# A change to a kernel

A Trainium2 kernel in Tile for eight cores. Each change is traced through the code before it is run; then its result is given, and at the end why.

## The reference

~~~python
import numpy as np
import jax
import jax.numpy as jnp
def _softmax(x, axis=-1):
    return jax.nn.softmax(x, axis=axis)
def _gelu(x):
    return jax.nn.gelu(x, approximate=True)
def _silu(x):
    return jax.nn.silu(x)
def _sigmoid(x):
    return jax.nn.sigmoid(x)
def _layernorm(x, axis=-1, eps=1e-05):
    m = jnp.mean(x, axis=axis, keepdims=True)
    v = jnp.var(x, axis=axis, keepdims=True)
    return (x - m) / jnp.sqrt(v + eps)
def _scatter_add(tgt, idx, src, axis=0):
    return tgt.at[idx].add(src)
def _segment_sum(src, seg, n):
    return jax.ops.segment_sum(src, seg, n)
kernel_name = 'mk_adaln_d1_jaxref_r4_e0b12a'
def setup_float32(seed: int=0):
    np.random.seed(seed)
    _w = jnp.asarray
    def _L0_attn_setup():
        import jax, jax.numpy as jnp
        import numpy as np
        key = jax.random.key(0)
        k1, k2, k3 = jax.random.split(key, 3)
        N, S, D = (8, 512, 256)
        x = jax.random.normal(k1, (N, S, D), dtype=jnp.float32)
        std = np.sqrt(2.0 / D).astype(np.float32)
        w_lhs = jax.random.normal(k2, (1, 1, D), dtype=jnp.float32) * std
        w_rhs = jax.random.normal(k3, (1, 1, D), dtype=jnp.float32) * std
        return {'x': x, 'w_lhs': w_lhs, 'w_rhs': w_rhs}
    _L0_attn_in = _L0_attn_setup()
    def _L0_ffn_setup():
        import jax, jax.numpy as jnp
        import numpy as np
        HIDDEN = 256
        INTER = 1024
        key = jax.random.key(0)
        k1, k2, k3, k4, k5 = jax.random.split(key, 5)
        hidden_states = jax.random.normal(k1, (4, 512, HIDDEN), dtype=jnp.float32)
        W1 = jax.random.normal(k2, (HIDDEN, INTER), dtype=jnp.float32) * (1.0 / np.sqrt(HIDDEN))
        b1 = jax.random.normal(k3, (INTER,), dtype=jnp.float32) * 0.02
        W2 = jax.random.normal(k4, (INTER, HIDDEN), dtype=jnp.float32) * (1.0 / np.sqrt(INTER))
        b2 = jax.random.normal(k5, (HIDDEN,), dtype=jnp.float32) * 0.02
        return {'hidden_states': hidden_states, 'W1': W1, 'b1': b1, 'W2': W2, 'b2': b2}
    _L0_ffn_in = _L0_ffn_setup()
    _L0_c = _w((lambda *s: np.random.randn(*s).astype(np.float32) * 0.05)(8, 256))
    _L0_wmod = _w((lambda *s: np.random.randn(*s).astype(np.float32) * 0.05)(256, 6 * 256) * 256 ** (-0.5))
    _d = {'L0_attn_x': _L0_attn_in['x'], 'L0_attn_w_lhs': _L0_attn_in['w_lhs'], 'L0_attn_w_rhs': _L0_attn_in['w_rhs'], 'L0_ffn_W1': _L0_ffn_in['W1'], 'L0_ffn_b1': _L0_ffn_in['b1'], 'L0_ffn_W2': _L0_ffn_in['W2'], 'L0_ffn_b2': _L0_ffn_in['b2'], 'L0_c': _L0_c, 'L0_wmod': _L0_wmod}
    _x0 = _d['L0_attn_x']
    _d['L0_attn_x'] = jax.random.normal(jax.random.fold_in(jax.random.key(0), 1), (8, 1024, 256), dtype=_x0.dtype)
    del _x0
    return _d
def reference_float32(L0_attn_x, L0_attn_w_lhs, L0_attn_w_rhs, L0_ffn_W1, L0_ffn_b1, L0_ffn_W2, L0_ffn_b2, L0_c, L0_wmod):
    def _L0_attn_ref(x, w_lhs, w_rhs):
        import jax, jax.numpy as jnp
        import numpy as np
        lhs = x * w_lhs
        rhs = x * w_rhs
        scores = jnp.einsum('nsd,ntd->nst', lhs, rhs)
        attn = jax.nn.softmax(scores, axis=2)
        return jnp.einsum('nst,ntd->nsd', attn, x)
    def _L0_ffn_ref(hidden_states, W1, b1, W2, b2):
        import jax, jax.numpy as jnp
        import numpy as np
        HIDDEN = 256
        INTER = 1024
        h = jax.nn.relu(jnp.einsum('bsh,hi->bsi', hidden_states, W1) + b1)
        return jnp.einsum('bsi,ih->bsh', h, W2) + b2
    x = L0_attn_x
    mod = (_silu(L0_c) @ L0_wmod).reshape(L0_c.shape[0], 6, 1, -1)
    sa, ca, ga, sb, cb, gb = (mod[:, 0], mod[:, 1], mod[:, 2], mod[:, 3], mod[:, 4], mod[:, 5])
    ga = (2 * (ga >= 0) - 1) * jnp.maximum(jnp.abs(ga), 0.25)
    gb = (2 * (gb >= 0) - 1) * jnp.maximum(jnp.abs(gb), 0.25)
    h = _layernorm(x, axis=-1) * (1 + ca) + sa
    x = x + ga * _L0_attn_ref(h, L0_attn_w_lhs, L0_attn_w_rhs)
    h = _layernorm(x, axis=-1) * (1 + cb) + sb
    x = x + gb * _L0_ffn_ref(h, L0_ffn_W1, L0_ffn_b1, L0_ffn_W2, L0_ffn_b2)
    return x
_drawn_inputs = setup_float32
def setup_float32(seed=0):
    import zlib
    import numpy as np
    out = dict(_drawn_inputs(seed))
    spreads = {}
    factors = {'L0_attn_w_lhs': 8.0, 'L0_attn_w_rhs': 8.0, 'L0_ffn_b1': 8.0, 'L0_ffn_b2': 8.0}
    for name, (base, spread) in spreads.items():
        noise = np.random.default_rng([zlib.crc32(name.encode()), seed]).standard_normal(out[name].shape)
        drawn = base * np.exp(spread * noise) if base else spread * noise
        out[name] = jnp.asarray(drawn.astype(out[name].dtype))
    for name, factor in factors.items():
        out[name] = (out[name] * factor).astype(out[name].dtype)
    return out
def setup_inputs():
    return {k: jnp.asarray(v).astype(jnp.bfloat16) for k, v in setup_float32(0).items()}
def reference(**inputs):
    out = reference_float32(**{k: v.astype(jnp.float32) for k, v in inputs.items()})
    return jax.tree.map(lambda v: v.astype(jnp.bfloat16), out)
~~~

## The kernel

This version passes the check below. Lines that stand in the diff are not repeated here, as marked.

~~~python
from concourse import bass, mybir
from concourse.libnrt import PhysicalAddress, logical_to_physical_core_id, get_dma_mask_from_physical
from concourse.masks import make_identity
ET = mybir.EngineType
ALU = mybir.AluOpType
ACT = mybir.ActivationFunctionType
AX = mybir.AxisListType
BF = mybir.dt.bfloat16
F32 = mybir.dt.float32
def input_shard_spec():
    return {"L0_attn_x": (("core_a", "core_b", "hbm"), None, None),
            "L0_c": (("core_a", "core_b", "hbm"), None)}
def gather_to_rank0(tc, cc, srcs, slots, ov):
    nc = tc.nc
    for arm in tc.SwitchCoreId(engines=[ET.Pool, ET.SP], n=256):
        base = arm.logical - arm.logical % 8
        r = arm.logical % 8
        node = arm.pa.node_id
        root = PhysicalAddress.from_phys(logical_to_physical_core_id(base, node), node)
        if r == 0:
            cc.wait_entry_barrier(synchronizes=[])
            total = 0
            for q in range(1, 8):
                total += bin(get_dma_mask_from_physical(logical_to_physical_core_id(base + q, node), root.phys)).count("1")
            for j in range(len(srcs)):
                nc.sync.dma_start(out=ov[:, 0, j, :], in_=srcs[j][:])
                cc.wait_inc(cc.sems[j], total, acquire=[slots[j][:]])
                nc.sync.dma_start(out=ov[:, 1:8, j, :], in_=slots[j][:, 1:8, :])
        else:
            mask = get_dma_mask_from_physical(arm.pa.phys, root.phys)
            for j in range(len(srcs)):
                cc.remote_dma(slots[j][:, r, :], srcs[j][:], remote_sem=cc.sems[j],
                              pid=root.pnc, routing_id=root.rid, dma_engine_mask=mask)
def kernel(tc, ins, outs):
# ... lines 35 to 46 stand in the diff
        res = [cp.tile([128, 256], BF, name=f"res{j}") for j in range(NB)]
        with tc.collective(replica_groups=[list(range(8))], shared_outs=[e[:] for e in slots], sems=NB) as cc:
            with tc.manual_schedule(engines={ET.PE, ET.Activation, ET.DVE, ET.Pool, ET.SP}):
                cT = cp.tile([128, 2], BF, name="cT")
# ... lines 51 to 71 stand in the diff
                zero = cp.tile([128, 512], BF, name="zero")
                nc.vector.memset(zero[:], 0.0)
                ident = cp.tile([128, 128], BF, name="ident")
                make_identity(nc, ident[:])
                eps = cp.tile([128, 1], F32, name="eps")
                nc.vector.memset(eps[:], 1e-5)
                one = cp.tile([128, 1], F32, name="one")
# ... lines 79 to 101 stand in the diff
                    nc.scalar.activation(out=rs[q][:], in_=rs[q][:], func=ACT.Exp, scale=-0.5)
                u = cp.tile([128, 2], F32, name="u")
                ua = cp.tile([128, 2], F32, name="ua")
# ... lines 105 to 111 stand in the diff
                nc.scalar.activation(out=th[:], in_=th[:], func=ACT.Exp, scale=-1.0)
                nc.gpsimd.tensor_tensor(out=u[:], in0=wlr[:, 0, :], in1=wlr[:, 1, :], op=ALU.mult)
                nc.gpsimd.tensor_scalar(out=sgn[:], in0=u[:], scalar1=0.0, scalar2=2.0, op0=ALU.is_ge, op1=ALU.mult)
                nc.gpsimd.tensor_tensor(out=sc[:], in0=th[:], in1=cT[:], op=ALU.mult)
# ... lines 116 to 134 stand in the diff
                stats(2, 3)
                rstd(1)
                nc.scalar.activation(out=ua[:], in_=ua[:], func=ACT.Ln)
                nc.scalar.activation(out=ua[:], in_=ua[:], func=ACT.Exp, scale=0.5)
                pm = columns(0)
                normalise(0)
# ... lines 141 to 148 stand in the diff
                nb = [cp.tile([128, 1], F32, name=f"nb{h}") for h in range(2)]
                def transposes(h):
                    pts = [psT.tile([128, 512], BF, name=f"ptx{h}{k}", tag="t") for k in range(2)]
                    for j in range(4):
                        for k in range(2):
                            nc.tensor.transpose(pts[k][:, j * 128:(j + 1) * 128], xn[h * 4 + j][:, k * 128:(k + 1) * 128], ident[:])
# ... lines 155 to 292 stand in the diff
                x2 = [cp.tile([128, 256], BF, name=f"x2{i}") for i in range(NB)]
                s2 = [cp.tile([128, 6], F32, name=f"s2{i}") for i in range(NB)]
                lc = cp.tile([128, NB], F32, name="lc")
                rl = cp.tile([128, NB], F32, name="rl")
                m2 = cp.tile([128, NB, 2], F32, name="m2")
# ... lines 298 to 307 stand in the diff
                        nc.vector.tensor_scalar(out=lc[:, i:i + 1], in0=po[i][:, 256:257], scalar1=1e-37, scalar2=None, op0=ALU.max)
                    nc.vector.reciprocal(out=rl[:, pair[0]:pair[1] + 1], in_=lc[:, pair[0]:pair[1] + 1])
                    after_sums()
                    for i in pair:
                        nc.vector.scalar_tensor_tensor(out=row256(x1, i), in0=po[i][:, 0:256], scalar=rl[:, i:i + 1], in1=row256(xg, i),
                                                       op0=ALU.mult, op1=ALU.add)
                        if i == pair[0]:
                            after_first()
                    for i in pair:
                        nc.vector.bn_stats(out=s2[i][:], in_=row256(x1, i))
# ... lines 318 to 324 stand in the diff
                    nc.scalar.activation(out=r2[:, sl], in_=r2[:, sl], func=ACT.Exp, scale=-0.5)
                def centre(g):
                    for i in (2 * g, 2 * g + 1):
                        nc.vector.tensor_scalar(out=x2[i][:], in0=row256(x1, i), scalar1=m2[:, i, 0:1], scalar2=r2[:, i:i + 1],
                                                op0=ALU.subtract, op1=ALU.mult)
                def turn(g):
                    p2 = psT.tile([128, 2, 256], BF, name=f"p2{g}", tag="t")
                    for k in range(2):
                        for q in range(2):
# ... lines 334 to 350 stand in the diff
                        nc.tensor.matmul(pf[:], lhsT=hs[g][:, n, q * 128:(q + 1) * 128], rhs=w2g[:, n, :], start=(n == 0), stop=(n == 7))
                def finish(i, pf):
                    nc.vector.tensor_tensor(out=res[i][:], in0=pf[:], in1=row256(xb, i), op=ALU.add)
                def ffn2(i):
                    pf = psV.tile([128, 256], F32, name=f"pf{i}", tag="v")
                    ffn2_into(i, pf)
                    finish(i, pf)
                okb = cp.tile([128, NB], BF, name="okb")
                col1 = cp.tile([128, 1], BF, name="col1")
                nc.gpsimd.memset(col1[:], 1.0)
                count = cp.tile([1, 1], mybir.dt.int32, name="count")
                def in_range():
                    nc.vector.tensor_scalar(out=okb[:], in0=lc[:], scalar1=0.5e-32 * VSCALE, scalar2=okC[:], op0=ALU.is_ge, op1=ALU.mult)
                def tally():
                    pk = psT.tile([1, NB], F32, name="pk", tag="t")
                    nc.tensor.matmul(pk[:], lhsT=col1[:], rhs=okb[:], start=True, stop=True)
                    return pk
                def report(pk):
                    with nc.allow_low_precision(reason="a count of at most 1024"):
                        nc.vector.tensor_reduce(out=count[:], in_=pk[:], axis=AX.X, op=ALU.add)
                def true_max():
# ... lines 372 to 388 stand in the diff
                        PT = wp.tile([128, NB, 128], BF, name="PT")
# ... lines 390 to 396 stand in the diff
                        nc.vector.scalar_tensor_tensor(out=xq[:], in0=pq[:, 0:256], scalar=rq[:], in1=xg[:, c256], op0=ALU.mult, op1=ALU.add)
                        sq = wp.tile([128, 6], F32, name="sq")
                        nc.vector.bn_stats(out=sq[:], in_=xq[:])
                        mq = wp.tile([128, 2], F32, name="mq")
                        nc.vector.bn_aggr(out=mq[:], in_=sq[:])
                        rr = wp.tile([128, 1], F32, name="rr")
                        nc.scalar.activation(out=rr[:], in_=mq[:, 1:2], func=ACT.Ln, bias=eps[:])
# ... lines 404 to 410 stand in the diff
                        pz = psT.tile([128, 2, 128], BF, name="pz", tag="t")
                        for k in range(2):
# ... lines 413 to 419 stand in the diff
                scales(0)
                attend(2)
                attend(3)
                residual(1)
                scales(1)
                centre(0)
                attend(4)
                attend(5)
                turn(0)
                residual(2)
                scales(2)
                centre(1)
                attend(6)
                attend(7)
                ffn1(0, range(0, 4), "AAAA")
                pk = []
                residual(3, after_sums=lambda: (in_range(), pk.append(tally())), after_first=lambda: report(pk[0]))
                ffn1(0, range(4, 6), "AA")
                turn(1)
                ffn1(0, range(6, 8), "DD")
                scales(3)
                pf01 = [psV.tile([128, 256], F32, name=f"pf{i}", tag="v") for i in range(2)]
                for i in range(2):
                    ffn2_into(i, pf01[i])
                good = nc.values_load(count[0:1, 0:1], min_val=0, max_val=1024)
                with tc.If(good < 1024):
                    true_max()
                    ffn1(0, range(8), "ADADADAD")
                    for i in range(2):
                        ffn2_into(i, pf01[i])
                centre(2)
                finish(0, pf01[0])
                finish(1, pf01[1])
                centre(3)
                turn(2)
                for g in range(1, 4):
                    ffn1(g, range(0, 4), "ADAD")
                    if g == 1:
                        turn(3)
                    ffn1(g, range(4, 8), "ADAD")
                    ffn2(2 * g)
                    ffn2(2 * g + 1)
            gather_to_rank0(tc, cc, res, slots, ov)
~~~

## The check

Each version is built for the chip and then run in the instruction-level simulator with its race detector on. The run must end, and the outputs must be finite and agree with the reference within bounds. A version can fail by a data race, a semaphore race, a deadlock, NaN or inf, wrong values, a read of memory that it has not written, or a refusal by the build. The simulator fills memory that was never written with NaN and refuses most reads of bytes that still belong to an earlier tile. Tile gives a tile its slot at its first write; tiles of one tag take their slots in the order in which the code first writes them, while other ready work may be reordered; a deadlock over slots is found when the kernel is built. The race detector takes semaphore waits and drains, with what follows from them, as order. Queue order serves between TensorE's matmuls and transposes, except in the row-tile case below; on another engine it does not order a compute instruction's write after an earlier compute instruction's read, whatever the distance. It also counts as data races, when nothing orders them, two engines on one PSUM bank and 32-partition quadrant, reads included; two matmuls from different row tiles of one tiling mode into one bank and quadrant; and two Pool instructions in which different Q7 cores both read or both write the same 16 partitions, the cores being counted from each operand's start partition. A wait on an engine's compute instruction covers its earlier compute instructions. Most reads of SBUF or PSUM bytes last written under another tensor's name are refused, padding included.

## Change 1, to the kernel above

~~~diff
--- before.py
+++ after.py
@@ -35,12 +35,12 @@
     nc = tc.nc
     x, out = ins["L0_attn_x"], outs[0]
     NB = 8
-    TOP, SHIFT, VSCALE = 84.0, 70.0, 2.0 ** -10
+    TOP, SHIFT, VSCALE = 84.0, 78.0, 2.0 ** -10
     ov = out[:, :, :].rearrange("r (p j) d -> p r j d", j=NB)
     xv = x[0, :, :].rearrange("(p j) d -> p j d", j=NB)
     with tc.sbuf_pool(name="const", bufs=1) as cp, \
             tc.sbuf_pool(name="work", bufs=2) as wp, \
-            tc.psum_pool(name="psA", bufs=4) as psA, \
+            tc.psum_pool(name="psA", bufs=2) as psA, \
             tc.psum_pool(name="psV", bufs=2) as psV, \
             tc.psum_pool(name="psT", bufs=2) as psT:
         slots = [cp.tile([128, 8, 256], BF, name=f"ev{j}") for j in range(NB)]
@@ -51,21 +51,22 @@
                 wlr = cp.tile([128, 2, 2], BF, name="wlr")
                 nc.scalar.dma_start(out=cT[:], in_=ins["L0_c"][0, :].rearrange("(k p) -> p k", p=128))
                 nc.scalar.preload_act_table_set("natural_log_exp_and_others")
-                xa = [cp.tile([128, 4, 256], BF, name=f"xa{h}") for h in range(2)]
+                xa = cp.tile([128, 8, 256], BF, name="xa")
                 wm = [cp.tile([128, 2, 512], BF, name=f"wm{h}") for h in range(3)]
                 wmv = ins["L0_wmod"][:, :].rearrange("(k p) n -> p k n", p=128)
                 w1 = cp.tile([128, 2, 1024], BF, name="w1")
                 w2 = cp.tile([128, 8, 256], BF, name="w2")
                 b1 = cp.tile([128, 8], BF, name="b1")
-                b2r = cp.tile([1, 256], BF, name="b2r")
-                nc.sync.dma_start(out=xa[0][:], in_=xv[:, 0:4, :])
+                b2 = cp.tile([128, 2], BF, name="b2")
+                nc.sync.dma_start(out=xa[:, 0:2, :], in_=xv[:, 0:2, :])
+                nc.sync.dma_start(out=xa[:, 2:4, :], in_=xv[:, 2:4, :])
                 nc.sync.dma_start(out=wlr[:, 0, :], in_=ins["L0_attn_w_lhs"][0, 0, :].rearrange("(k p) -> p k", p=128))
                 nc.sync.dma_start(out=wlr[:, 1, :], in_=ins["L0_attn_w_rhs"][0, 0, :].rearrange("(k p) -> p k", p=128))
                 nc.sync.dma_start(out=wm[0][:], in_=wmv[:, :, 0:512])
-                nc.sync.dma_start(out=xa[1][:], in_=xv[:, 4:8, :])
+                nc.sync.dma_start(out=xa[:, 4:8, :], in_=xv[:, 4:8, :])
                 nc.sync.dma_start(out=wm[1][:], in_=wmv[:, :, 512:1024])
                 nc.sync.dma_start(out=wm[2][:], in_=wmv[:, :, 1024:1536])
-                nc.sync.dma_start(out=b2r[:], in_=ins["L0_ffn_b2"][:].rearrange("(o d) -> o d", o=1))
+                nc.sync.dma_start(out=b2[:], in_=ins["L0_ffn_b2"][:].rearrange("(k p) -> p k", p=128))
                 nc.sync.dma_start(out=w2[:], in_=ins["L0_ffn_W2"][:, :].rearrange("(k p) n -> p k n", p=128))
                 nc.sync.dma_start(out=w1[:], in_=ins["L0_ffn_W1"][:, :].rearrange("(k p) n -> p k n", p=128))
                 nc.sync.dma_start(out=b1[:], in_=ins["L0_ffn_b1"][:].rearrange("(k p) -> p k", p=128))
@@ -79,23 +80,22 @@
                 nc.vector.memset(one[:], 1.0)
                 ones = cp.tile([128, 128], BF, name="ones")
                 nc.gpsimd.memset(ones[:], 1.0)
-                vv = [cp.tile([128, 257], BF, name=f"v{i}") for i in range(NB)]
-                for i in range(NB):
-                    nc.gpsimd.memset(vv[i][:, 256:257], 0.5 * VSCALE)
-                pw = psA.tile([128, 512], F32, name="pw", tag="a")
+                vv = cp.tile([128, NB, 257], BF, name="vv")
+                nc.gpsimd.memset(vv[:, :, 256:257], 0.5 * VSCALE)
+                pw = psA.tile([128, 2, 512], F32, name="pw", tag="a")
                 for n in range(11):
-                    nc.tensor.matmul(pw[:], lhsT=zero[:, 0:128], rhs=zero[:], start=True, stop=True)
+                    nc.tensor.matmul(pw[:, 0, :], lhsT=zero[:, 0:128], rhs=zero[:], start=True, stop=True)
                 st = cp.tile([128, 8, 6], F32, name="st")
                 mv = cp.tile([128, 8, 2], F32, name="mv")
                 rs = [cp.tile([128, 2], F32, name=f"rs{q}") for q in range(4)]
                 xn = [cp.tile([128, 256], BF, name=f"xn{i}") for i in range(NB)]
                 def stats(*blocks):
                     for i in blocks:
-                        nc.vector.bn_stats(out=st[:, i, :], in_=xa[i // 4][:, i % 4, :])
+                        nc.vector.bn_stats(out=st[:, i, :], in_=xa[:, i, :])
                     for i in blocks:
                         nc.vector.bn_aggr(out=mv[:, i, :], in_=st[:, i, :])
                 def normalise(i):
-                    nc.vector.tensor_scalar(out=xn[i][:], in0=xa[i // 4][:, i % 4, :], scalar1=mv[:, i, 0:1],
+                    nc.vector.tensor_scalar(out=xn[i][:], in0=xa[:, i, :], scalar1=mv[:, i, 0:1],
                                             scalar2=rs[i // 2][:, i % 2:i % 2 + 1], op0=ALU.subtract, op1=ALU.mult)
                 def rstd(q):
                     nc.scalar.activation(out=rs[q][:], in_=mv[:, 2 * q:2 * q + 2, 1], func=ACT.Ln, bias=eps[:])
@@ -105,7 +105,6 @@
                 sgn = cp.tile([128, 2], F32, name="sgn")
                 th = cp.tile([128, 2], F32, name="th")
                 sc = cp.tile([128, 2], BF, name="sc")
-                scb = cp.tile([128, 2, 128], BF, name="scb")
                 nc.gpsimd.tensor_scalar(out=th[:], in0=cT[:], scalar1=-80.0, scalar2=None, op0=ALU.max)
                 nc.scalar.activation(out=th[:], in_=th[:], func=ACT.Exp, scale=-1.0)
                 nc.scalar.activation(out=th[:], in_=th[:], func=ACT.Ln, bias=one[:])
@@ -116,19 +115,13 @@
                 nc.gpsimd.tensor_scalar(out=sgn[:], in0=sgn[:], scalar1=1.0, scalar2=None, op0=ALU.subtract)
                 nc.gpsimd.tensor_tensor(out=ua[:], in0=u[:], in1=sgn[:], op=ALU.mult)
                 nc.gpsimd.tensor_scalar(out=ua[:], in0=ua[:], scalar1=1e-37, scalar2=None, op0=ALU.max)
-                for k in range(2):
-                    nc.gpsimd.tensor_copy(out=scb[:, k, :], in_=sc[:, k:k + 1].to_broadcast([128, 128]))
-                modT = cp.tile([128, 4, 2], F32, name="modT")
-                def columns(half):
-                    base = half * 3
-                    pm = psV.tile([128, 4], F32, name=f"pm{half}", tag="v")
-                    for v in range(2):
-                        for h in range(2):
-                            col = v * 2 + h
-                            off = (base + v) * 256 + h * 128
-                            for k in range(2):
-                                nc.tensor.matmul(pm[:, col:col + 1], lhsT=wm[off // 512][:, k, off % 512:off % 512 + 128],
-                                                 rhs=sc[:, k:k + 1], start=(k == 0), stop=(k == 1))
+                mod = cp.tile([128, 6, 2], F32, name="mod")
+                def columns(h):
+                    pm = psV.tile([128, 4], F32, name=f"pm{h}", tag="v")
+                    for col in range(4):
+                        for k in range(2):
+                            nc.tensor.matmul(pm[:, col:col + 1], lhsT=wm[h][:, k, col * 128:(col + 1) * 128],
+                                             rhs=sc[:, k:k + 1], start=(k == 0), stop=(k == 1))
                     return pm
                 stats(0, 1)
                 rstd(0)
@@ -141,8 +134,9 @@
                 normalise(1)
                 normalise(2)
                 normalise(3)
-                nc.vector.tensor_tensor(out=modT[:, 0, :], in0=pm[:, 0:2], in1=ua[:], op=ALU.mult)
-                nc.vector.scalar_tensor_tensor(out=modT[:, 1, :], in0=pm[:, 2:4], scalar=1.0, in1=ua[:], op0=ALU.add, op1=ALU.mult)
+                ab = cp.tile([128, 2, 2], F32, name="ab")
+                nc.vector.tensor_tensor(out=ab[:, 0, :], in0=pm[:, 0:2], in1=ua[:], op=ALU.mult)
+                nc.vector.scalar_tensor_tensor(out=ab[:, 1, :], in0=pm[:, 2:4], scalar=1.0, in1=ua[:], op0=ALU.add, op1=ALU.mult)
                 aT = [cp.tile([128, 2, 512], BF, name=f"aT{h}") for h in range(2)]
                 bT = cp.tile([128, 2, 1024], BF, name="bT")
                 sq = [cp.tile([128, 2, 512], BF, name=f"sq{h}") for h in range(2)]
@@ -155,138 +149,130 @@
                     return pts
                 def fill_a(h, k, pts, engine):
                     if engine == "A":
-                        nc.scalar.activation(out=aT[h][:, k, :], in_=pts[k][:], func=ACT.Identity, bias=modT[:, 0, k:k + 1], scale=modT[:, 1, k:k + 1])
+                        nc.scalar.activation(out=aT[h][:, k, :], in_=pts[k][:], func=ACT.Identity, bias=ab[:, 0, k:k + 1], scale=ab[:, 1, k:k + 1])
                     else:
-                        nc.vector.tensor_scalar(out=aT[h][:, k, :], in0=pts[k][:], scalar1=modT[:, 1, k:k + 1], scalar2=modT[:, 0, k:k + 1],
+                        nc.vector.tensor_scalar(out=aT[h][:, k, :], in0=pts[k][:], scalar1=ab[:, 1, k:k + 1], scalar2=ab[:, 0, k:k + 1],
                                                 op0=ALU.mult, op1=ALU.add)
                 def fill_b(h, k):
                     nc.vector.tensor_scalar(out=bT[:, k, h * 512:(h + 1) * 512], in0=aT[h][:, k, :], scalar1=sgn[:, k:k + 1], scalar2=None, op0=ALU.mult)
                 def norms(h):
-                    pn = psT.tile([128, 512], F32, name=f"pn{h}", tag="t")
+                    pn = psV.tile([128, 512], F32, name=f"pn{h}", tag="v")
                     for k in range(2):
                         nc.tensor.matmul(pn[:], lhsT=ones[:], rhs=sq[h][:, k, :], start=(k == 0), stop=(k == 1))
                     return pn
                 def largest(h, pn):
                     nc.vector.tensor_reduce(out=nb[h][:], in_=pn[:], axis=AX.X, op=ALU.max, negate=True)
-                P = [cp.tile([128, 1024], BF, name=f"P{i}") for i in range(NB)]
-                S = {}
-                def scores(i, n):
-                    ps = psA.tile([128, 512], F32, name=f"S{i}{n}", tag="a")
+                P = cp.tile([128, NB, 1024], BF, name="P")
+                def scores(ps, half, i, n):
                     for k in (1, 0):
-                        nc.tensor.matmul(ps[:], lhsT=bT[:, k, i * 128:(i + 1) * 128],
-                                         rhs=aT[n][:, k, :], start=(k == 1), stop=(k == 0))
-                    S[i, n] = ps
-                def exponent(i, n, shift):
-                    nc.scalar.activation(out=P[i][:, n * 512:(n + 1) * 512], in_=S[i, n][:], func=ACT.Exp, bias=shift[:], scale=1.0)
+                        nc.tensor.matmul(ps[:, half, :], lhsT=bT[:, k, i * 128:(i + 1) * 128], rhs=aT[n][:, k, :],
+                                         start=(k == 1), stop=(k == 0))
+                def pair_scores(i, n):
+                    ps = psA.tile([128, 2, 512], F32, name=f"S{i}{n}", tag="a")
+                    for q in range(2):
+                        scores(ps, q, i + q, n)
+                    return ps
+                def pair_exponent(i, n, ps, shift):
+                    nc.scalar.activation(out=P[:, i:i + 2, n * 512:(n + 1) * 512], in_=ps[:], func=ACT.Exp, bias=shift[:], scale=1.0)
+                def whole_row(i, shift):
+                    ps = psA.tile([128, 2, 512], F32, name=f"S{i}", tag="a")
+                    for n in range(2):
+                        scores(ps, n, i, n)
+                    nc.scalar.activation(out=P[:, i, :], in_=ps[:].rearrange("p a b -> p (a b)"), func=ACT.Exp, bias=shift[:], scale=1.0)
                 pts = transposes(0)
                 fill_a(0, 0, pts, "A")
                 fill_a(0, 1, pts, "D")
                 fill_b(0, 1)
                 fill_b(0, 0)
                 nc.gpsimd.tensor_tensor(out=sq[0][:], in0=aT[0][:], in1=aT[0][:], op=ALU.mult)
-                for i in range(4):
-                    scores(i, 0)
+                s00 = pair_scores(0, 0)
+                s20 = pair_scores(2, 0)
                 junk = cp.tile([128, 256], F32, name="junk")
                 nm7 = cp.tile([128, 1], F32, name="nm7")
-                nr7 = cp.tile([128, 1], F32, name="nr7")
-                r7 = rs[3][:, 1:2]
-                x7 = xa[1][:, 3, :]
                 stats(4, 5)
-                nc.scalar.activation(out=junk[:], in_=x7, func=ACT.Copy, scale=-1.0 / 256, accum_out=nm7[:])
-                nc.scalar.activation(out=junk[:], in_=x7, func=ACT.Square, bias=nm7[:], accum_out=nr7[:])
+                nc.scalar.activation(out=junk[:], in_=xa[:, 7, :], func=ACT.Copy, scale=-1.0 / 4096, accum_out=nm7[:])
+                nc.scalar.activation(out=junk[:], in_=xa[:, 7, :], func=ACT.Square, scale=1.0 / 16, bias=nm7[:], accum_out=mv[:, 7, 1:2])
+                nc.vector.tensor_copy(out=mod[:, 0:2, :].rearrange("p a b -> p (a b)"), in_=pm[:])
                 rstd(2)
                 stats(6)
-                nc.scalar.activation(out=r7, in_=nr7[:], func=ACT.Ln, bias=eps[:], scale=1.0 / 256)
-                nc.scalar.activation(out=r7, in_=r7, func=ACT.Exp, scale=-0.5)
-                nc.scalar.activation(out=rs[3][:, 0:1], in_=mv[:, 6, 1:2], func=ACT.Ln, bias=eps[:])
-                nc.scalar.activation(out=rs[3][:, 0:1], in_=rs[3][:, 0:1], func=ACT.Exp, scale=-0.5)
-                nc.scalar.activation(out=nr7[:], in_=nm7[:], func=ACT.Copy, scale=r7)
-                nc.scalar.activation(out=xn[7][:], in_=x7, func=ACT.Identity, scale=r7, bias=nr7[:])
-                for i in (4, 5, 6):
+                nc.vector.tensor_scalar(out=mv[:, 7, 0:1], in0=nm7[:], scalar1=-16.0, scalar2=None, op0=ALU.mult)
+                rstd(3)
+                for i in (4, 5):
                     normalise(i)
                 pn = norms(0)
+                for i in (6, 7):
+                    normalise(i)
                 largest(0, pn)
                 nC0 = cp.tile([128, 1], F32, name="nC0")
                 nc.vector.tensor_scalar(out=nC0[:], in0=nb[0][:], scalar1=TOP, scalar2=-SHIFT, op0=ALU.add, op1=ALU.min)
-                for i in range(4):
-                    exponent(i, 0, nC0)
-                prs = []
-                def row(h):
-                    pr = psV.tile([128, 512], F32, name=f"pr{h}", tag="v")
-                    for k in range(2):
-                        nc.tensor.matmul(pr[:], lhsT=scb[:, k, :], rhs=wm[h][:, k, :], start=(k == 0), stop=(k == 1))
-                    prs.append(pr)
-                row(0)
+                pair_exponent(0, 0, s00, nC0)
+                pm = columns(1)
+                nc.vector.tensor_copy(out=mod[:, 2:4, :].rearrange("p a b -> p (a b)"), in_=pm[:])
                 pts = transposes(1)
-                row(1)
                 fill_a(1, 1, pts, "D")
-                fill_a(1, 0, pts, "D")
-                nc.vector.tensor_tensor(out=sq[1][:], in0=aT[1][:], in1=aT[1][:], op=ALU.mult)
-                scores(0, 1)
-                scores(1, 1)
+                fill_a(1, 0, pts, "A")
+                nc.vector.tensor_tensor(out=sq[1][:, 1, :], in0=aT[1][:, 1, :], in1=aT[1][:, 1, :], op=ALU.mult)
+                nc.scalar.activation(out=sq[1][:, 0, :], in_=aT[1][:, 0, :], func=ACT.Square)
+                pair_exponent(2, 0, s20, nC0)
+                pm = columns(2)
+                nc.vector.tensor_copy(out=mod[:, 4:6, :].rearrange("p a b -> p (a b)"), in_=pm[:])
+                s01 = pair_scores(0, 1)
                 pn = norms(1)
+                largest(1, pn)
+                nC1 = cp.tile([128, 1], F32, name="nC1")
+                okC = cp.tile([128, 1], F32, name="okC")
+                nc.vector.tensor_scalar(out=nC1[:], in0=nb[1][:], scalar1=TOP, scalar2=nC0[:], op0=ALU.add, op1=ALU.min)
                 fill_b(1, 1)
                 fill_b(1, 0)
-                largest(1, pn)
-                nC1 = cp.tile([128, 1], F32, name="nC1")
-                nc.vector.tensor_scalar(out=nC1[:], in0=nb[1][:], scalar1=TOP, scalar2=nC0[:], op0=ALU.add, op1=ALU.min)
-                nC0b = cp.tile([128, 1], F32, name="nC0b")
-                okC = cp.tile([128, 1], F32, name="okC")
-                nc.vector.tensor_scalar(out=nC0b[:], in0=nb[1][:], scalar1=nb[0][:], scalar2=0.5, op0=ALU.add, op1=ALU.mult)
-                nc.vector.tensor_scalar(out=nC0b[:], in0=nC0b[:], scalar1=TOP, scalar2=nC0[:], op0=ALU.add, op1=ALU.min)
-                nc.vector.tensor_tensor(out=okC[:], in0=nC0b[:], in1=nC0[:], op=ALU.is_equal)
-                def gate(src, name):
-                    mag = cp.tile([128, 256], F32, name=name + "m")
-                    nc.vector.tensor_scalar(out=mag[:], in0=src, scalar1=-1.0, scalar2=None, op0=ALU.mult)
-                    sg_ = cp.tile([128, 256], F32, name=name + "s")
-                    nc.vector.tensor_scalar(out=sg_[:], in0=src, scalar1=0.0, scalar2=0.5, op0=ALU.is_ge, op1=ALU.subtract)
-                    nc.vector.tensor_tensor(out=mag[:], in0=mag[:], in1=src, op=ALU.max)
-                    g = cp.tile([128, 256], F32, name=name)
-                    nc.vector.scalar_tensor_tensor(out=g[:], in0=mag[:], scalar=0.25, in1=sg_[:], op0=ALU.max, op1=ALU.mult)
-                    return g
-                exponent(0, 1, nC1)
-                exponent(1, 1, nC1)
-                scores(2, 1)
-                exponent(2, 1, nC1)
-                ga = gate(prs[1][:, 0:256], "ga")
-                gs = cp.tile([128, 256], F32, name="gs")
-                nc.vector.scalar_tensor_tensor(out=gs[:], in0=prs[0][:, 0:256], scalar=2.0, in1=ga[:], op0=ALU.mult, op1=ALU.mult)
-                g1 = cp.tile([128, 256], BF, name="g1")
-                nc.vector.scalar_tensor_tensor(out=g1[:], in0=prs[0][:, 256:512], scalar=1.0, in1=ga[:], op0=ALU.add, op1=ALU.mult)
-                nc.vector.tensor_scalar(out=g1[:], in0=g1[:], scalar1=VSCALE, scalar2=None, op0=ALU.mult)
+                nc.vector.tensor_tensor(out=okC[:], in0=nC1[:], in1=nC0[:], op=ALU.is_equal)
+                gt = cp.tile([128, 2, 2], F32, name="gt")
+                sg_ = cp.tile([128, 2, 2], F32, name="sg_")
+                g_ = mod[:, 2:6:3, :]
+                nc.gpsimd.tensor_scalar(out=sg_[:], in0=g_, scalar1=0.0, scalar2=2.0, op0=ALU.is_ge, op1=ALU.mult)
+                nc.gpsimd.tensor_scalar(out=sg_[:], in0=sg_[:], scalar1=1.0, scalar2=None, op0=ALU.subtract)
+                nc.gpsimd.tensor_tensor(out=gt[:], in0=sg_[:], in1=g_, op=ALU.mult)
+                nc.gpsimd.tensor_scalar(out=gt[:], in0=gt[:], scalar1=0.25, scalar2=None, op0=ALU.max)
+                nc.gpsimd.tensor_scalar(out=mod[:, 1:5:3, :], in0=mod[:, 1:5:3, :], scalar1=1.0, scalar2=None, op0=ALU.add)
+                nc.gpsimd.tensor_tensor(out=gt[:], in0=gt[:], in1=sg_[:], op=ALU.mult)
+                cols = cp.tile([128, 4, 2], F32, name="cols")
+                nc.gpsimd.tensor_tensor(out=cols[:, 0, :], in0=mod[:, 1, :], in1=gt[:, 0, :], op=ALU.mult)
+                nc.gpsimd.tensor_tensor(out=cols[:, 1, :], in0=mod[:, 0, :], in1=gt[:, 0, :], op=ALU.mult)
+                nc.gpsimd.tensor_scalar(out=cols[:, 0, :], in0=cols[:, 0, :], scalar1=VSCALE, scalar2=None, op0=ALU.mult)
+                dg = [cp.tile([128, 2, 2, 128], BF, name=f"dg{h}") for h in range(2)]
+                sp = [cp.tile([128, 2, 256], BF, name=f"sp{h}") for h in range(2)]
+                def diagonal(h):
+                    for v in range(2):
+                        for k in range(2):
+                            nc.gpsimd.tensor_scalar(out=dg[h][:, v, k, :], in0=ident[:], scalar1=cols[:, 2 * h + v, k:k + 1], scalar2=None, op0=ALU.mult)
+                def spread(h):
+                    pg = psV.tile([128, 512], F32, name=f"pg{h}", tag="v")
+                    nc.tensor.matmul(pg[:], lhsT=ones[:], rhs=dg[h][:].rearrange("p a b c -> p (a b c)"), start=True, stop=True)
+                    nc.vector.tensor_copy(out=sp[h][:].rearrange("p a b -> p (a b)"), in_=pg[:])
+                diagonal(0)
+                s21 = pair_scores(2, 1)
+                pair_exponent(0, 1, s01, nC1)
+                pair_exponent(2, 1, s21, nC1)
+                whole_row(4, nC1)
+                spread(0)
                 for i in range(NB):
-                    nc.vector.tensor_tensor(out=vv[i][:, 0:256], in0=xn[i][:], in1=g1[:], op=ALU.mult)
+                    nc.vector.tensor_tensor(out=vv[:, i, 0:256], in0=xn[i][:], in1=sp[0][:, 0, :], op=ALU.mult)
                 xg = cp.tile([128, NB * 256], F32, name="xg")
                 def row256(t, i):
                     return t[:, i * 256:(i + 1) * 256]
-                for i in range(NB):
-                    nc.gpsimd.tensor_tensor(out=row256(xg, i), in0=xa[i // 4][:, i % 4, :], in1=gs[:], op=ALU.add)
-                scores(3, 1)
-                exponent(3, 1, nC1)
-                for i in range(4, 6):
-                    for n, shift in ((0, nC0b), (1, nC1)):
-                        scores(i, n)
-                        exponent(i, n, shift)
-                row(2)
-                pm = columns(1)
-                gb = gate(prs[2][:, 256:512], "gb")
-                gbh = cp.tile([128, 256], BF, name="gbh")
-                nc.vector.tensor_scalar(out=gbh[:], in0=gb[:], scalar1=2.0, scalar2=None, op0=ALU.mult)
-                nc.vector.tensor_copy(out=modT[:, 2, :], in_=pm[:, 0:2])
-                nc.vector.tensor_scalar(out=modT[:, 3, :], in0=pm[:, 2:4], scalar1=1.0, scalar2=None, op0=ALU.add)
-                for n, shift in ((0, nC0b), (1, nC1)):
-                    scores(6, n)
-                    exponent(6, n, shift)
-                pb = psV.tile([128, 256], F32, name="pb", tag="v")
-                nc.tensor.matmul(pb[:], lhsT=ones[0:1, :], rhs=b2r[:], start=True, stop=True)
-                for n, shift in ((0, nC0b), (1, nC1)):
-                    scores(7, n)
-                    exponent(7, n, shift)
-                gb2 = cp.tile([128, 256], F32, name="gb2")
-                nc.vector.scalar_tensor_tensor(out=gb2[:], in0=pb[:], scalar=2.0, in1=gb[:], op0=ALU.mult, op1=ALU.mult)
+                for i in range(2):
+                    nc.gpsimd.tensor_tensor(out=row256(xg, i), in0=xa[:, i, :], in1=sp[0][:, 1, :], op=ALU.add)
+                nc.gpsimd.tensor_copy(out=cols[:, 2, :], in_=gt[:, 1, :])
+                nc.gpsimd.tensor_tensor(out=cols[:, 3, :], in0=b2[:], in1=gt[:, 1, :], op=ALU.mult)
+                diagonal(1)
+                for i in range(2, NB):
+                    nc.gpsimd.tensor_tensor(out=row256(xg, i), in0=xa[:, i, :], in1=sp[0][:, 1, :], op=ALU.add)
+                whole_row(5, nC1)
+                whole_row(6, nC1)
+                spread(1)
+                whole_row(7, nC1)
                 w2g = cp.tile([128, 8, 256], BF, name="w2g")
                 for k in range(8):
-                    nc.gpsimd.tensor_tensor(out=w2g[:, k, :], in0=w2[:, k, :], in1=gbh[:], op=ALU.mult)
+                    nc.gpsimd.tensor_tensor(out=w2g[:, k, :], in0=w2[:, k, :], in1=sp[1][:, 0, :], op=ALU.mult)
                 x2T = cp.tile([128, 2, 1024], BF, name="x2T")
                 x1 = cp.tile([128, NB * 256], F32, name="x1")
                 xb = cp.tile([128, NB * 256], F32, name="xb")
@@ -298,10 +284,13 @@
                 r2 = cp.tile([128, NB], F32, name="r2")
                 po = [None] * NB
                 def attend(i):
-                    pool, tag = (psA, "a") if 2 <= i < 6 else (psV, "v")
-                    po[i] = pool.tile([128, 257], F32, name=f"po{i}", tag=tag)
+                    if not 2 <= i < 6:
+                        po[i] = psV.tile([128, 257], F32, name=f"po{i}", tag="v")[:]
+                    elif i % 2 == 0:
+                        pp = psA.tile([128, 2, 512], F32, name=f"po{i}", tag="a")
+                        po[i], po[i + 1] = pp[:, 0, 0:257], pp[:, 1, 0:257]
                     for t in range(8):
-                        nc.tensor.matmul(po[i][:], lhsT=P[t][:, i * 128:(i + 1) * 128], rhs=vv[t][:], start=(t == 0), stop=(t == 7))
+                        nc.tensor.matmul(po[i], lhsT=P[:, t, i * 128:(i + 1) * 128], rhs=vv[:, t, :], start=(t == 0), stop=(t == 7))
                 def residual(g, after_sums=lambda: None, after_first=lambda: None):
                     pair = (2 * g, 2 * g + 1)
                     for i in pair:
@@ -318,7 +307,7 @@
                     for i in pair:
                         nc.vector.bn_aggr(out=m2[:, i, :], in_=s2[i][:])
                     for i in pair:
-                        nc.gpsimd.tensor_tensor(out=row256(xb, i), in0=row256(x1, i), in1=gb2[:], op=ALU.add)
+                        nc.gpsimd.tensor_tensor(out=row256(xb, i), in0=row256(x1, i), in1=sp[1][:, 1, :], op=ALU.add)
                 def scales(g):
                     sl = slice(2 * g, 2 * g + 2)
                     nc.scalar.activation(out=r2[:, sl], in_=m2[:, sl, 1], func=ACT.Ln, bias=eps[:])
@@ -334,17 +323,20 @@
                             nc.tensor.transpose(p2[:, k, q * 128:(q + 1) * 128], x2[2 * g + q][:, k * 128:(k + 1) * 128], ident[:])
                     for k in range(2):
                         nc.scalar.activation(out=x2T[:, k, g * 256:(g + 1) * 256], in_=p2[:, k, :], func=ACT.Identity,
-                                             bias=modT[:, 2, k:k + 1], scale=modT[:, 3, k:k + 1])
+                                             bias=mod[:, 3, k:k + 1], scale=mod[:, 4, k:k + 1])
                 hs = [cp.tile([128, 8, 256], BF, name=f"hs{g}") for g in range(4)]
                 def ffn1(g, chunks, engines):
                     for n, e in zip(chunks, engines):
-                        ph = psA.tile([128, 256], F32, name=f"ph{g}{n}", tag="a")
-                        for k in range(2):
-                            nc.tensor.matmul(ph[:], lhsT=w1[:, k, n * 128:(n + 1) * 128], rhs=x2T[:, k, g * 256:(g + 1) * 256], start=(k == 0), stop=(k == 1))
+                        if n % 2 == 0:
+                            pair = psA.tile([128, 2, 512], F32, name=f"ph{g}{n}", tag="a")
+                        ph = pair[:, n % 2, 0:256]
+                        for k in range(2):
+                            nc.tensor.matmul(ph, lhsT=w1[:, k, n * 128:(n + 1) * 128], rhs=x2T[:, k, g * 256:(g + 1) * 256],
+                                             start=(k == 0), stop=(k == 1))
                         if e == "A":
-                            nc.scalar.activation(out=hs[g][:, n, :], in_=ph[:], func=ACT.Relu, bias=b1[:, n:n + 1], scale=1.0)
+                            nc.scalar.activation(out=hs[g][:, n, :], in_=ph, func=ACT.Relu, bias=b1[:, n:n + 1], scale=1.0)
                         else:
-                            nc.vector.tensor_scalar(out=hs[g][:, n, :], in0=ph[:], scalar1=b1[:, n:n + 1], scalar2=0.0, op0=ALU.add, op1=ALU.max)
+                            nc.vector.tensor_scalar(out=hs[g][:, n, :], in0=ph, scalar1=b1[:, n:n + 1], scalar2=0.0, op0=ALU.add, op1=ALU.max)
                 def ffn2_into(i, pf):
                     g, q = i // 2, i % 2
                     for n in range(8):
@@ -372,17 +364,14 @@
                     with tc.For_i(0, NB) as i:
                         c128, c256 = bass.ds(i * 128, 128), bass.ds(i * 256, 256)
                         Pr = wp.tile([128, 1024], BF, name="Pr")
-                        nm = wp.tile([128, 2], F32, name="nm")
-                        ps = []
+                        nm = wp.tile([128, 1], F32, name="nm")
+                        ps = psA.tile([128, 1024], F32, name="M", tag="a")
                         for n in range(2):
-                            p_ = psA.tile([128, 512], F32, name=f"M{n}", tag="a")
                             for k in range(2):
-                                nc.tensor.matmul(p_[:], lhsT=bT[:, k, c128], rhs=aT[n][:, k, :], start=(k == 0), stop=(k == 1))
-                            nc.vector.tensor_reduce(out=nm[:, n:n + 1], in_=p_[:], axis=AX.X, op=ALU.max, negate=True)
-                            ps.append(p_)
-                        nc.vector.tensor_tensor(out=nm[:, 0:1], in0=nm[:, 0:1], in1=nm[:, 1:2], op=ALU.min)
-                        for n in range(2):
-                            nc.scalar.activation(out=Pr[:, n * 512:(n + 1) * 512], in_=ps[n][:], func=ACT.Exp, bias=nm[:, 0:1], scale=1.0)
+                                nc.tensor.matmul(ps[:, n * 512:(n + 1) * 512], lhsT=bT[:, k, c128], rhs=aT[n][:, k, :],
+                                                 start=(k == 0), stop=(k == 1))
+                        nc.vector.tensor_reduce(out=nm[:], in_=ps[:], axis=AX.X, op=ALU.max, negate=True)
+                        nc.scalar.activation(out=Pr[:], in_=ps[:], func=ACT.Exp, bias=nm[:], scale=1.0)
                         pt = psT.tile([128, NB, 128], BF, name="Mt", tag="t")
                         for t in range(NB):
                             nc.tensor.transpose(pt[:, t, :], Pr[:, t * 128:(t + 1) * 128], ident[:])
@@ -390,7 +379,7 @@
                         nc.vector.tensor_copy(out=PT[:], in_=pt[:])
                         pq = psA.tile([128, 257], F32, name="pq", tag="a")
                         for t in range(NB):
-                            nc.tensor.matmul(pq[:], lhsT=PT[:, t, :], rhs=vv[t][:], start=(t == 0), stop=(t == 7))
+                            nc.tensor.matmul(pq[:], lhsT=PT[:, t, :], rhs=vv[:, t, :], start=(t == 0), stop=(t == 7))
                         rq = wp.tile([128, 1], F32, name="rq")
                         nc.vector.reciprocal(out=rq[:], in_=pq[:, 256:257])
                         xq = wp.tile([128, 256], F32, name="xq")
@@ -404,7 +393,7 @@
                         nc.scalar.activation(out=rr[:], in_=rr[:], func=ACT.Exp, scale=-0.5)
                         yq = wp.tile([128, 256], BF, name="yq")
                         nc.vector.tensor_scalar(out=yq[:], in0=xq[:], scalar1=mq[:, 0:1], scalar2=rr[:], op0=ALU.subtract, op1=ALU.mult)
-                        nc.vector.tensor_tensor(out=xb[:, c256], in0=xq[:], in1=gb2[:], op=ALU.add)
+                        nc.vector.tensor_tensor(out=xb[:, c256], in0=xq[:], in1=sp[1][:, 1, :], op=ALU.add)
                         nc.vector.tensor_copy(out=x1[:, c256], in_=xq[:])
                         nc.vector.tensor_copy(out=m2[:, bass.ds(i, 1), :].rearrange("p a b -> p (a b)"), in_=mq[:])
                         nc.vector.tensor_copy(out=r2[:, bass.ds(i, 1)], in_=rr[:])
@@ -413,7 +402,7 @@
                             nc.tensor.transpose(pz[:, k, :], yq[:, k * 128:(k + 1) * 128], ident[:])
                         for k in range(2):
                             nc.scalar.activation(out=x2T[:, k, c128], in_=pz[:, k, :], func=ACT.Identity,
-                                                 bias=modT[:, 2, k:k + 1], scale=modT[:, 3, k:k + 1])
+                                                 bias=mod[:, 3, k:k + 1], scale=mod[:, 4, k:k + 1])
                 attend(0)
                 attend(1)
                 residual(0)
~~~

### Trace

1. The hunks, in order.
 - Constants and pools: SHIFT 70 to 78; psA goes from 4 to 2 buffers.
 - Loads: `xa` becomes one tile loaded in three DMAs; `b2` [128,2] replaces `b2r`.
 - `vv` becomes [128,8,257], with one memset of column 256 to `0.5 * VSCALE`; `pw` becomes [128,2,512].
 - `scb` and `modT` go; `mod` [128,6,2] and a per-`wm` `columns(h)` come in.
 - `ab` holds the scale and bias of a; `pn` moves from psT to psV; scores go in two-bank tiles; `P` is one tile.
 - Block 7 statistics write into `mv`; `nC0b` goes; gates are computed on Pool as columns and spread by a ones matmul (`dg`, `pg`, `sp`).
 - `attend`, `ffn1` and `true_max` use two-bank tiles; biases read `mod` and `sp[1]`.

2. PSUM space. A [128,2,512] F32 tile takes 4096 bytes, two banks. psA is 2 x 2 = 4 banks, psV 2, psT 2 (`Mt` is 8*128*2 = 2048 bytes). The total is 8 banks, which the Trainium skill's PSUM page gives as the whole. It fits.

3. psA order: pw 0, s00 1, s20 0, s01 1, s21 0, S4 1, S5 0, S6 1, S7 0, po2 1, po4 0, ph00 1, ph02 0. Does any first write wait on something behind it?
 - s01 waits for `pair_exponent(0, 0, s00, nC0)`, which needs `largest(0, pn)`. That pn's matmuls precede s01 on TensorE.
 - s21 waits for the exponent of s20, issued before the exponent that needs nC1.
 - S4 waits for the exponent of s01, which needs nC1 from pn1; that stands before s21 on TensorE.
 - po2 takes the slot of S6; ph00 waits for `residual(1)`, ph02 for `residual(2)`, both issued earlier on DVE.
 There is no cycle.

4. psV order: pm0, pn0, pm1, pm2, pn1, pg0, pg1, po0, po1. pm1 waits for the `mod[:, 0:2, :]` copy, pm2 for `largest(0, pn)`, pn1 for the copy of pm1, pg0 for the copy of pm2, pg1 for `largest(1, pn)`. Each stands earlier in code. psT now holds only the transposes before `turn`. This closes.

5. Bank sharing. `ph = pair[:, n % 2, 0:256]` puts even n in the first bank and odd n in the second, since 512 F32 values are 2 KiB. With "AD" ScalarE reads one bank while DVE reads the other. po2 and po3 are likewise in separate banks. Every `ffn1` range begins at an even n (0, 4, 6), so `pair` is always set. `po[3]` and `po[5]` are set by `attend(2)` and `attend(4)`. No collision appears.

6. Operand legality. Pool reads `mod`, `gt`, `cols`, `ident`, `dg`, `sp`, `b2`: all SBUF. The PSUM tiles pm and pg are copied out by DVE. `in_=ps[:]` in `pair_exponent` covers two banks on ScalarE; the skill's advanced-details page states that one instruction may read several banks. Each matmul writes one bank. The step slices `2:6:3` and `1:5:3` select 2,5 and 1,4. Closed.

7. Does `mod` hold the right vectors? `columns(h)` takes wm[h] columns 0..511: h=0 is sa, ca; h=1 is ga, sb; h=2 is cb, gb. So `g_` is (ga, gb), indices 1 and 4 become 1+ca and 1+cb, and index 3 is sb. `turn` uses bias `mod[:, 3]` and scale `mod[:, 4]`: right. `ab` reads pm 0:2 (sa) and 2:4 (ca): right.

8. Block 7. nm7 = sum(-x/4096) = -mean/16. Square of x/16 - mean/16, summed, is the variance. `mv[:, 7, 0:1]` = -16*nm7 = mean. Then `rstd(3)` reads variances 6 and 7, both written. Right.

9. Shift. Columns 0..511 use nC0 in rows 0..3 and nC1 in rows 4..7; `okC` is their equality and sends any difference to `true_max`. The squared norms of a have mean near 81 (256 * 0.318) and deviation near 11, so a maximum below 162 is expected, giving -78 for both. A row maximum near 20 to 30 gives a sum around e^-52 or so, far above the 0.5e-32 test and within bfloat16's range. No overflow or NaN appears.

10. The gate. Old: `op0=ALU.is_ge, op1=ALU.subtract` with 0.5 gave sg_ = ±0.5, so `ga` was half the reference gate. `g1` was (1+ca) * half gate * VSCALE. The sum column held 0.5 * VSCALE. The quotient po/lc was (0.5 * ga * V * sum P xn (1+ca)) / (0.5 * V * sum P): the full gate. `gs` carried an explicit 2.0, as did `gbh` and `gb2`.

11. New: sg_ = is_ge * 2.0, then minus 1.0, so ±1. gt = sg_ * g_ = |g|, maximum with 0.25, times sg_: the full gate. For raw ga = 0.01 this is 0.25, where the old value was 0.125.

12. Then `cols[:, 0, :]` = (1+ca) * gt, times VSCALE: a full gate with no half. Does another line halve it? `diagonal(0)` multiplies `ident` by the column; `spread(0)` sums over partitions with ones, leaving the value itself; `vv[:, i, 0:256]` = xn * `sp[0][:, 0, :]`. None halves.

13. Was the sum column raised to match? The changed line reads `nc.gpsimd.memset(vv[:, :, 256:257], 0.5 * VSCALE)`. It is still half. `residual` takes lc from column 256, `rl` is its reciprocal, and `x1` = po * rl + xg. With ga = 0.25: 0.25 * V * N / (0.5 * V * L) = 0.5 * N/L, against the reference's 0.25 * N/L. The attention term, other than its shift sa, is doubled.

14. Could the omitted lines compensate? The reads of the quotient are printed: `lc` from `po[i][:, 256:257]`, then `reciprocal`, then the product. `true_max` uses the same `vv` and `pq[:, 256:257]`, so it doubles too. The additive `sp[0][:, 1, :]` = sa * ga matches the old `gs`, and `w2g` and `sp[1][:, 1, :]` match the old full values; so only the attention term changes.

15. Size. Attention is peaked here: score deviation is about 8 over 1024 columns, so N/L is of order 0.5 to 1 per element. The error in x1 is about 0.25 times that, on x of order 1, in every row, and passes through the layernorm into the feed-forward. This is far beyond bfloat16 rounding.

16. Remaining places. `dg[0]` is written by Pool before `spread(0)`, `cols[:, 2:4]` before `diagonal(1)`, and `b2` by its DMA; Tile orders these. The `xg` additions follow the `sp[0]` copy. No unwritten read is seen.

17. Weighing. Slots, banks, operands and ranges close. The certain fault on every schedule is the full gate over a half-weighted denominator, giving finite outputs with a doubled attention term. The forecast is wrong values.

Verdict before the run: it gives wrong values (chance of passing: 4 in 100).

### Result

The version gave wrong values.

~~~text
AssertionError: relative error 1.892074e-01 > 2e-2
assert 0.18920739661376418 < 0.02
~~~

## Trying a fix

Step 13 found it: the full gate in `cols[:, 0, :]` over a sum column of `0.5 * VSCALE` doubles the attention term, hence relative error 1.892074e-01 against 2e-2. Halving that column's factor repairs both consumers, `residual` and `true_max`, and leaves the `in_range` threshold unchanged.

~~~diff
--- before.py
+++ after.py
@@ -238,5 +238,5 @@
                 nc.gpsimd.tensor_tensor(out=cols[:, 0, :], in0=mod[:, 1, :], in1=gt[:, 0, :], op=ALU.mult)
                 nc.gpsimd.tensor_tensor(out=cols[:, 1, :], in0=mod[:, 0, :], in1=gt[:, 0, :], op=ALU.mult)
-                nc.gpsimd.tensor_scalar(out=cols[:, 0, :], in0=cols[:, 0, :], scalar1=VSCALE, scalar2=None, op0=ALU.mult)
+                nc.gpsimd.tensor_scalar(out=cols[:, 0, :], in0=cols[:, 0, :], scalar1=0.5 * VSCALE, scalar2=None, op0=ALU.mult)
                 dg = [cp.tile([128, 2, 2, 128], BF, name=f"dg{h}") for h in range(2)]
                 sp = [cp.tile([128, 2, 256], BF, name=f"sp{h}") for h in range(2)]
~~~

The numerator now carries 0.5 * VSCALE, as column 256 does, so the quotient is the full gate times N/L. The additive column sa * ga is stored separately and stays full. The patch adds no tile, instruction or dependence, and halving is exact in bfloat16. The remaining risk is a second numerical fault, in the block 7 statistics or the spread columns, hidden under the large error; both closed on reading. Chance of passing: 91 in 100.

The patched version passed the check.

The run confirms that the halved factor brings the outputs within bounds. It was the patch's one edited line, so the run tested it alone; the patched version was not run on a chip. The patch cures the fault and gives up no overlap and no part of the change. The sum column is another place to mend: `VSCALE` there, with the bound in `in_range` doubled.

## Why change 1 failed

The deciding rule comes from the code: the value columns and the sum column of `vv` must carry the same constant factor, because `residual` and `true_max` divide one by the other. Before the change, `gate` subtracted 0.5 to form its sign, so `g1` carried the same half as the sum column, while `gs`, `gbh` and `gb2` each restored theirs with 2.0. A chip would compute the same doubled term (not run).

The trace in hindsight. The cause matches. Steps 10 to 13 decided it and hold. Step 6 lists `dg` among the tiles that Pool reads, but Pool only writes it and TensorE reads it; its point that all of them lie in SBUF holds. The failing run reached its final comparison, and the patched version passed with the slots, banks and operands of steps 2 to 6 unchanged. Step 9's ranges and step 15's size were estimates; the measured error agrees with a large fault. Step 14 speaks of omitted lines, but none is missing there: the marked lines stand in the diff, and the reciprocal and the product are printed. No second fault showed.

To carry over. When a rewrite rebuilds a gate or weight that multiplies an attention numerator, carry every constant factor through both the value columns and the sum column, and through any threshold on the sum.
